# A change to a kernel

A Trainium2 kernel in Tile. Each change is traced through the code before it is run; then its result is given, and at the end why.

## The kernel

This version passes the check below.

~~~python
from contextlib import ExitStack
import concourse.bass as bass
import concourse.tile as tile
from concourse import mybir
from concourse.masks import make_identity
from concourse._compat import with_exitstack
FP = mybir.dt.float32
AF = mybir.ActivationFunctionType
ALU = mybir.AluOpType
P = 128
L = 256
DM = 128
NH = 2
NS = 16
DTR = 8
KC = 4
TB = 512
NSEQ = TB // L
NTT = TB // P
NE = 8
NF = 4
NC = 2
NU = NS // NC * NH
UPE = NU // NE
LAG = 3
EPS = 1e-5
@with_exitstack
def kernel_body(
    ctx: ExitStack,
    tc: tile.TileContext,
    x: bass.AP,
    in_wT: bass.AP,
    conv_w: bass.AP,
    conv_b: bass.AP,
    xp_wT: bass.AP,
    dt_wT: bass.AP,
    dt_b: bass.AP,
    A_log: bass.AP,
    D: bass.AP,
    out_wT: bass.AP,
    g1: bass.AP,
    b1: bass.AP,
    g2: bass.AP,
    b2: bass.AP,
    w1T: bass.AP,
    fb1: bass.AP,
    w2T: bass.AP,
    fb2: bass.AP,
    Wg: bass.AP,
    Wu: bass.AP,
    Wd: bass.AP,
    out: bass.AP,
):
    nc = tc.nc
    NG = x.shape[0] // TB
    xg = x.rearrange("(g c p) d -> g p c d", p=P, c=NTT)
    og = out.rearrange("(g c p) d -> g p c d", p=P, c=NTT)
    const = ctx.enter_context(tc.tile_pool(name="const", bufs=1))
    act = ctx.enter_context(tc.tile_pool(name="act", bufs=2))
    scan = ctx.enter_context(tc.tile_pool(name="scan", bufs=2))
    small = ctx.enter_context(tc.tile_pool(name="small", bufs=4))
    dram = ctx.enter_context(tc.tile_pool(name="dram", bufs=2, space=bass.MemoryType.DRAM))
    ps = ctx.enter_context(tc.tile_pool(name="ps", bufs=5, space=bass.MemoryType.PSUM))
    ps_acc = ctx.enter_context(tc.tile_pool(name="ps_acc", bufs=1, space=bass.MemoryType.PSUM))
    def psum(name):
        return ps.tile([P, TB], FP, tag="ps", name=name)
    def tmp(name):
        return act.tile([P, TB], FP, tag="tmp", bufs=10, name=name)
    def load(name, shape, src):
        t = const.tile(shape, FP, tag=name, name=name)
        nc.scalar.dma_start(out=t, in_=src)
        return t
    def column(name, src, n):
        return load(name, [P, n], src.rearrange("(n p) -> p n", p=P))
    x_tiles = {}
    def load_x(g):
        x_tiles[g] = act.tile([P, NTT, DM], FP, tag="xt", bufs=3, name=f"xt{g}")
        nc.sync.dma_start(out=x_tiles[g], in_=xg[g])
    load_x(0)
    g1_sb = column("g1", g1, 1)
    b1_sb = column("b1", b1, 1)
    inw = load("inw", [P, 2 * NH * P], in_wT)
    cw = load("cw", [P, NH, KC], conv_w.rearrange("(h p) k -> p h k", p=P))
    cb = column("cb", conv_b, NH)
    xpw = load("xpw", [P, NH, DTR + 2 * NS], xp_wT.rearrange("(h p) r -> p h r", p=P))
    dtw = load("dtw", [DTR, NH * P], dt_wT)
    dtb = column("dtb", dt_b, NH)
    A_sb = load("A", [P, NH, NS], A_log.rearrange("(h p) n -> p h n", p=P))
    D_sb = column("D", D, NH)
    outw = load("outw", [P, NH, DM], out_wT.rearrange("(h p) d -> p h d", p=P))
    g2_sb = column("g2", g2, 1)
    b2_sb = column("b2", b2, 1)
    w1 = load("w1", [P, NF * P], w1T)
    fb1_sb = column("fb1", fb1, NF)
    w2 = load("w2", [P, NF, DM], w2T.rearrange("(f p) d -> p f d", p=P))
    fb2_bc = load("fb2", [P, DM], fb2.partition_broadcast(P))
    wg = const.tile([P, NE, NF * P], FP, tag="wg", name="wg")
    wu = const.tile([P, NE, NF * P], FP, tag="wu", name="wu")
    wd = const.tile([P, NE, NF, DM], FP, tag="wd", name="wd")
    def load_expert(e):
        nc.sync.dma_start(out=wg[:, e, :], in_=Wg[e])
        nc.sync.dma_start(out=wu[:, e, :], in_=Wu[e])
        nc.sync.dma_start(out=wd[:, e], in_=Wd[e].rearrange("(f p) d -> p f d", p=P))
    ident = const.tile([P, P], FP, tag="ident", name="ident")
    make_identity(nc, ident)
    mhalf = const.tile([P, NTT], FP, tag="mhalf", name="mhalf")
    nc.gpsimd.memset(mhalf, -0.5)
    nc.scalar.activation(A_sb, A_sb, AF.Exp)
    nc.vector.tensor_scalar(A_sb, A_sb, -1.0, None, ALU.mult)
    nc.vector.tensor_scalar(cw, cw, 0.5, None, ALU.mult)
    nc.vector.tensor_scalar(cb, cb, 0.5, None, ALU.mult)
    def layernorm(src, dst, name):
        st = small.tile([P, NTT, 6], FP, tag="st", name=f"st_{name}")
        mv = small.tile([P, NTT, 2], FP, tag="mv", name=f"mv_{name}")
        for c in range(NTT):
            nc.vector.bn_stats(st[:, c, :], src[:, c, :])
        for c in range(NTT):
            nc.vector.bn_aggr(mv[:, c, :], st[:, c, :])
        ve = small.tile([P, NTT], FP, tag="ve", name=f"ve_{name}")
        nc.vector.tensor_scalar(ve, mv[:, :, 1], EPS, None, ALU.add)
        rs = small.tile([P, NTT], FP, tag="rs", name=f"rs_{name}")
        nc.gpsimd.tensor_tensor(rs, ve, mhalf, ALU.pow)
        for c in range(NTT):
            nc.vector.tensor_scalar(
                dst[:, c, :], src[:, c, :], mv[:, c, 0:1], rs[:, c : c + 1], ALU.subtract, ALU.mult
            )
    def transpose(src, name):
        pt = psum(name)
        for c in range(NTT):
            nc.tensor.transpose(pt[:, bass.ts(c, P)], src[:, c, :], ident)
        return pt
    def as4(t):
        return t.rearrange("p (c d) -> p c d", d=DM)
    state = {}
    def stage_a(g):
        xt = x_tiles[g]
        xh = tmp(f"xh{g}")
        layernorm(xt, as4(xh), f"a{g}")
        pt = transpose(as4(xh), f"pxn{g}")
        xn = tmp(f"xn{g}")
        nc.scalar.activation(xn, pt, AF.Identity, bias=b1_sb[:, 0:1], scale=g1_sb[:, 0:1])
        yield
        xpad = act.tile([P, NH, NSEQ, L + KC - 1], FP, tag="xpad", bufs=1, name=f"xpad{g}")
        nc.gpsimd.memset(xpad[:, :, :, 0 : KC - 1], 0.0)
        xc = act.tile([P, NH, TB], FP, tag="xc", name=f"xc{g}")
        zg = act.tile([P, NH, TB], FP, tag="zg", name=f"zg{g}")
        for h in range(NH):
            pi = psum(f"pi{g}_{h}")
            nc.tensor.matmul(pi, lhsT=inw[:, bass.ts(h, P)], rhs=xn, start=True, stop=True)
            nc.scalar.copy(xpad[:, h, :, KC - 1 :], pi.rearrange("p (b l) -> p b l", b=NSEQ))
            hc = tmp(f"hc{g}_{h}")
            hv = hc.rearrange("p (b l) -> p b l", b=NSEQ)
            nc.vector.tensor_scalar(
                hv, xpad[:, h, :, 0:L], cw[:, h, 0:1], cb[:, h : h + 1], ALU.mult, ALU.add
            )
            for k in range(1, KC):
                nc.vector.scalar_tensor_tensor(
                    hv, xpad[:, h, :, k : k + L], cw[:, h, k : k + 1], hv, ALU.mult, ALU.add
                )
            th = tmp(f"th{g}_{h}")
            nc.scalar.activation(th, hc, AF.Tanh)
            nc.vector.scalar_tensor_tensor(xc[:, h, :], th, 1.0, hc, ALU.add, ALU.mult)
        for h in range(NH):
            pz = psum(f"pz{g}_{h}")
            nc.tensor.matmul(pz, lhsT=inw[:, bass.ts(NH + h, P)], rhs=xn, start=True, stop=True)
            tz = tmp(f"tz{g}_{h}")
            nc.scalar.activation(tz, pz, AF.Tanh, scale=0.5)
            nc.vector.scalar_tensor_tensor(zg[:, h, :], tz, 1.0, pz, ALU.add, ALU.mult)
        yield
        pd = psum(f"pd{g}")
        R = DTR + 2 * NS
        for h in range(NH):
            nc.tensor.matmul(pd[0:R, :], lhsT=xpw[:, h, :], rhs=xc[:, h, :], start=(h == 0), stop=(h == NH - 1))
        dbc = act.tile([R, TB], FP, tag="dbc", bufs=1, name=f"dbc{g}")
        nc.scalar.copy(dbc, pd[0:R, :])
        bc = dram.tile([2 * NS, TB], FP, tag="bc", name=f"bc{g}")
        nc.sync.dma_start(out=bc, in_=dbc[DTR:R, :])
        dt = act.tile([P, NH, TB], FP, tag="dt", name=f"dt{g}")
        u = act.tile([P, NH, TB], FP, tag="u", name=f"u{g}")
        ee = act.tile([P, NH, TB], FP, tag="ee", bufs=1, name=f"ee{g}")
        for h in range(NH):
            pv = psum(f"pv{g}_{h}")
            nc.tensor.matmul(pv, lhsT=dtw[:, bass.ts(h, P)], rhs=dbc[0:DTR, :], start=True, stop=True)
            nc.scalar.activation(ee[:, h, :], pv, AF.Abs, bias=dtb[:, h : h + 1])
            nc.scalar.activation(dt[:, h, :], pv, AF.Relu, bias=dtb[:, h : h + 1])
            nc.scalar.activation(ee[:, h, :], ee[:, h, :], AF.Exp, scale=-1.0)
            ww = tmp(f"ww{g}_{h}")
            nc.vector.tensor_scalar(ww, ee[:, h, :], 1.0, 1.0, ALU.add, ALU.subtract)
            nc.vector.tensor_sub(ww, ee[:, h, :], ww)
            nc.vector.tensor_add(dt[:, h, :], dt[:, h, :], ww)
        nc.scalar.activation(ee, ee, AF.Ln, bias=1.0)
        nc.vector.tensor_add(dt, dt, ee)
        nc.vector.tensor_mul(u, dt, xc)
        state[g] = dict(xc=xc, zg=zg, dt=dt, u=u, bc=bc)
    def unit_front(g, i):
        s = state[g]
        n0, h = (i // NH) * NC, i % NH
        if h == 0:
            for what, r0 in (("B", n0), ("C", NS + n0)):
                t = scan.tile([P, NC, TB], FP, tag=what, name=f"{what}{g}_{i}")
                nc.sync.dma_start(out=t, in_=s["bc"][r0 : r0 + NC, :].partition_broadcast(P))
                s[what, n0] = t
        dA = scan.tile([P, NC, TB], FP, tag="dA", name=f"dA{g}_{i}")
        for j in range(NC):
            nc.scalar.activation(dA[:, j, :], s["dt"][:, h, :], AF.Exp, scale=A_sb[:, h, n0 + j : n0 + j + 1])
        nc.gpsimd.memset(dA.rearrange("p n (b l) -> p (n b) l", l=L)[:, :, 0:1], 0.0)
        dBx = scan.tile([P, NC, TB], FP, tag="dBx", bufs=3, name=f"dBx{g}_{i}")
        nc.gpsimd.tensor_tensor(
            dBx, s["B", n0], s["u"][:, h : h + 1, :].to_broadcast([P, NC, TB]), ALU.mult
        )
        s["dA", i], s["dBx", i] = dA, dBx
    def unit_back(g, i):
        s = state[g]
        n0, h = (i // NH) * NC, i % NH
        dA, dBx = s.pop(("dA", i)), s.pop(("dBx", i))
        if n0 == 0:
            s["y", h] = ps_acc.tile([P, TB], FP, tag=f"y{h}", name=f"y{g}_{h}")
        hs = dBx.rearrange("p n t -> p (n t)")
        nc.vector.tensor_tensor_scan(hs, dA.rearrange("p n t -> p (n t)"), hs, 0.0, ALU.mult, ALU.add)
        nc.vector.tensor_mul(dBx, dBx, s["C", n0])
        for j in range(NC):
            nc.tensor.matmul(
                s["y", h], lhsT=ident, rhs=dBx[:, j, :], start=(n0 + j == 0), stop=(n0 + j == NS - 1)
            )
    def stage_c(g):
        s = state[g]
        xt = x_tiles[g]
        yt = act.tile([P, NH, TB], FP, tag="yt", bufs=1, name=f"yt{g}")
        for h in range(NH):
            nc.vector.scalar_tensor_tensor(
                yt[:, h, :], s["xc"][:, h, :], D_sb[:, h : h + 1], s["y", h], ALU.mult, ALU.add
            )
            nc.gpsimd.tensor_tensor(yt[:, h, :], yt[:, h, :], s["zg"][:, h, :], ALU.mult)
        po = psum(f"po{g}")
        for c in range(NTT):
            for h in range(NH):
                nc.tensor.matmul(
                    po[:, bass.ts(c, P)], lhsT=yt[:, h, bass.ts(c, P)], rhs=outw[:, h, :],
                    start=(h == 0), stop=(h == NH - 1),
                )
        x1 = tmp(f"x1{g}")
        xtf = xt.rearrange("p c d -> p (c d)")
        nc.vector.scalar_tensor_tensor(x1, po, 0.5, xtf, ALU.mult, ALU.add)
        yield
        xh = tmp(f"x1h{g}")
        layernorm(as4(x1), as4(xh), f"b{g}")
        pt = transpose(as4(xh), f"ph{g}")
        h2 = tmp(f"h2{g}")
        nc.scalar.activation(h2, pt, AF.Identity, bias=b2_sb[:, 0:1], scale=g2_sb[:, 0:1])
        res = tmp(f"res{g}")
        nc.gpsimd.tensor_tensor(res, x1, xtf, ALU.add)
        nc.gpsimd.tensor_tensor(
            as4(res), as4(res), fb2_bc[:, :].unsqueeze(1).to_broadcast([P, NTT, DM]), ALU.add
        )
        r = act.tile([P, NF, TB], FP, tag="r", bufs=1, name=f"r{g}")
        for f in range(NF):
            pf = psum(f"pf{g}_{f}")
            nc.tensor.matmul(pf, lhsT=w1[:, bass.ts(f, P)], rhs=h2, start=True, stop=True)
            nc.scalar.activation(r[:, f, :], pf, AF.Relu, bias=fb1_sb[:, f : f + 1])
        yield
        po = psum(f"pff{g}")
        for c in range(NTT):
            for f in range(NF):
                nc.tensor.matmul(
                    po[:, bass.ts(c, P)], lhsT=r[:, f, bass.ts(c, P)], rhs=w2[:, f, :],
                    start=(f == 0), stop=(f == NF - 1),
                )
        nc.vector.tensor_add(res, po, res)
        x2 = act.tile([P, NTT, DM], FP, tag="x2", name=f"x2{g}")
        layernorm(as4(res), x2, f"c{g}")
        pt = transpose(x2, f"px2{g}")
        x2T = act.tile([P, TB], FP, tag="x2T", name=f"x2T{g}")
        nc.scalar.copy(x2T, pt)
        state[g] = dict(x2=x2, x2T=x2T)
    def expert(g, e):
        s = state[g]
        if e == 0:
            s["acc"] = ps_acc.tile([P, TB], FP, tag="acc", name=f"acc{g}")
        hT = [None] * NF
        def up(f):
            pg = psum(f"pg{g}_{e}_{f}")
            nc.tensor.matmul(pg, lhsT=wg[:, e, bass.ts(f, P)], rhs=s["x2T"], start=True, stop=True)
            pu = psum(f"pu{g}_{e}_{f}")
            nc.tensor.matmul(pu, lhsT=wu[:, e, bass.ts(f, P)], rhs=s["x2T"], start=True, stop=True)
            th = act.tile([P, TB], FP, tag="eth", name=f"eth{g}_{e}_{f}")
            nc.scalar.activation(th, pg, AF.Tanh, scale=0.5)
            hT[f] = act.tile([P, TB], FP, tag="hT", bufs=4, name=f"hT{g}_{e}_{f}")
            nc.vector.scalar_tensor_tensor(hT[f], th, 1.0, pg, ALU.add, ALU.mult)
            nc.vector.tensor_mul(hT[f], hT[f], pu)
        def down(f):
            nc.tensor.matmul(
                s["acc"], lhsT=wd[:, e, f, :], rhs=hT[f],
                start=(e == 0 and f == 0), stop=(e == NE - 1 and f == NF - 1),
            )
        up(0)
        for f in range(1, NF):
            up(f)
            down(f - 1)
        down(NF - 1)
    def stage_e(g):
        s = state.pop(g)
        ao = tmp(f"ao{g}")
        nc.scalar.mul(ao, s["acc"], 0.5)
        pt = transpose(as4(ao), f"pao{g}")
        y = tmp(f"fin{g}")
        nc.vector.tensor_add(y, pt, s["x2"].rearrange("p c d -> p (c d)"))
        ot = act.tile([P, NTT, DM], FP, tag="ot", name=f"ot{g}")
        layernorm(as4(y), ot, f"e{g}")
        nc.sync.dma_start(out=og[g], in_=ot)
    for _ in stage_a(0):
        pass
    unit_front(0, 0)
    ahead = iter(())
    behind = iter(())
    for slot in range((NG + 1) * NE + LAG):
        g, i = divmod(slot, NE)
        if g < NG:
            if i == 0:
                behind = stage_c(g - 1) if g > 0 else iter(())
            if i == LAG:
                ahead = stage_a(g + 1) if g + 1 < NG else iter(())
            if i == LAG - 1 and g + 1 < NG:
                load_x(g + 1)
        elif i == 0 and g == NG:
            behind = stage_c(g - 1)
        for k in range(i * UPE, (i + 1) * UPE):
            if g < NG:
                if k + 1 < NU:
                    unit_front(g, k + 1)
                elif g + 1 < NG:
                    for _ in ahead:
                        pass
                    unit_front(g + 1, 0)
                unit_back(g, k)
        if slot < NE:
            load_expert(slot)
        next(behind, None)
        next(ahead, None)
        m, e = divmod(slot - NE - LAG, NE)
        if 0 <= m < NG:
            expert(m, e)
            if e == NE - 1:
                stage_e(m)
def kernel(**inputs):
    import numpy as _np
    import concourse.bacc as _bacc
    import concourse.tile as _tile
    from concourse import mybir as _mybir
    from concourse.bass_utils import run_bass_kernel_spmd as _run
    a = {k: _np.asarray(v) for k, v in inputs.items()}
    B, S, H = a["L0_attn_x"].shape
    arrays = {
        "x": a["L0_attn_x"].reshape(B * S, H),
        "in_wT": a["L0_attn_in_proj_w"].T,
        "conv_w": a["L0_attn_conv_w"][:, 0, :],
        "conv_b": a["L0_attn_conv_b"],
        "xp_wT": a["L0_attn_x_proj_w"].T,
        "dt_wT": a["L0_attn_dt_proj_w"].T,
        "dt_b": a["L0_attn_dt_proj_b"],
        "A_log": a["L0_attn_A_log"],
        "D": a["L0_attn_D"],
        "out_wT": a["L0_attn_out_proj_w"].T,
        "g1": a["L0_attn_ln1_g"],
        "b1": a["L0_attn_ln1_b"],
        "g2": a["L0_attn_ln2_g"],
        "b2": a["L0_attn_ln2_b"],
        "w1T": a["L0_attn_ffn_w1"].T,
        "fb1": a["L0_attn_ffn_b1"],
        "w2T": a["L0_attn_ffn_w2"].T,
        "fb2": a["L0_attn_ffn_b2"],
        "Wg": a["L0_ffn_Wg"],
        "Wu": a["L0_ffn_Wu"],
        "Wd": a["L0_ffn_Wd"],
    }
    arrays = {f"in_{k}_dram": _np.ascontiguousarray(v) for k, v in arrays.items()}
    nc = _bacc.Bacc("TRN2", target_bir_lowering=False, num_devices=1)
    args = [
        nc.dram_tensor(k, v.shape, _mybir.dt.from_np(v.dtype), kind="ExternalInput").ap()
        for k, v in arrays.items()
    ]
    args.append(nc.dram_tensor("out_0_dram", (B * S, H), FP, kind="ExternalOutput").ap())
    with _tile.TileContext(nc) as tc:
        kernel_body(tc, *args)
    r = _run(nc, [arrays], core_ids=[0])
    return _np.asarray(r.results[0]["out_0_dram"]).reshape(B, S, H)
~~~

## The check

Each version is built for the chip and then run in the instruction-level simulator with its race detector on. The run must end, and the outputs must be finite and agree with the reference within bounds. A version can fail by a data race, a semaphore race, a deadlock, NaN or inf, wrong values, a read of memory that it has not written, or a refusal by the build. The simulator fills memory that was never written with NaN and refuses most reads of bytes that still belong to an earlier tile. Tile gives a tile its slot at its first write; tiles of one tag take their slots in the order in which the code first writes them, while other ready work may be reordered; a deadlock over slots is found when the kernel is built. The race detector takes semaphore waits and drains, with what follows from them, as order. Queue order serves between TensorE's matmuls and transposes, except in the row-tile case below; on another engine it does not order a compute instruction's write after an earlier compute instruction's read, whatever the distance. It also counts as data races, when nothing orders them, two engines on one PSUM bank and 32-partition quadrant, reads included; two matmuls from different row tiles of one tiling mode into one bank and quadrant; and two Pool instructions in which different Q7 cores both read or both write the same 16 partitions, the cores being counted from each operand's start partition. A wait on an engine's compute instruction covers its earlier compute instructions. Most reads of SBUF or PSUM bytes last written under another tensor's name are refused, padding included.

## Change 1, to the kernel above

~~~diff
--- before.py
+++ after.py
@@ -20,10 +20,16 @@
 NE = 8
 NF = 4
 NC = 2
-NU = NS // NC * NH
-UPE = NU // NE
-LAG = 3
+NK = NH * NS
+NJ = NE * NF
+AHEAD = 2
+LAG_Y = 2
+LAG_D = 2
+FETCH = 4
+START_A = 15
 EPS = 1e-5
+FAR = 1e28
+SLOW = 1e-25
 @with_exitstack
 def kernel_body(
     ctx: ExitStack,
@@ -57,15 +63,14 @@
     og = out.rearrange("(g c p) d -> g p c d", p=P, c=NTT)
     const = ctx.enter_context(tc.tile_pool(name="const", bufs=1))
     act = ctx.enter_context(tc.tile_pool(name="act", bufs=2))
-    scan = ctx.enter_context(tc.tile_pool(name="scan", bufs=2))
+    scan = ctx.enter_context(tc.tile_pool(name="scan", bufs=3))
     small = ctx.enter_context(tc.tile_pool(name="small", bufs=4))
     dram = ctx.enter_context(tc.tile_pool(name="dram", bufs=2, space=bass.MemoryType.DRAM))
-    ps = ctx.enter_context(tc.tile_pool(name="ps", bufs=5, space=bass.MemoryType.PSUM))
-    ps_acc = ctx.enter_context(tc.tile_pool(name="ps_acc", bufs=1, space=bass.MemoryType.PSUM))
-    def psum(name):
-        return ps.tile([P, TB], FP, tag="ps", name=name)
-    def tmp(name):
-        return act.tile([P, TB], FP, tag="tmp", bufs=10, name=name)
+    ps = ctx.enter_context(tc.tile_pool(name="ps", bufs=1, space=bass.MemoryType.PSUM))
+    def bank(tag, name, bufs=1):
+        return ps.tile([P, TB], FP, tag=tag, bufs=bufs, name=name)
+    def wide(tag, name, bufs):
+        return act.tile([P, TB], FP, tag=tag, bufs=bufs, name=name)
     def load(name, shape, src):
         t = const.tile(shape, FP, tag=name, name=name)
         nc.scalar.dma_start(out=t, in_=src)
@@ -76,6 +81,7 @@
     def load_x(g):
         x_tiles[g] = act.tile([P, NTT, DM], FP, tag="xt", bufs=3, name=f"xt{g}")
         nc.sync.dma_start(out=x_tiles[g], in_=xg[g])
+    ctx.enter_context(tc.manual_schedule())
     load_x(0)
     g1_sb = column("g1", g1, 1)
     b1_sb = column("b1", b1, 1)
@@ -106,10 +112,12 @@
     mhalf = const.tile([P, NTT], FP, tag="mhalf", name="mhalf")
     nc.gpsimd.memset(mhalf, -0.5)
     nc.scalar.activation(A_sb, A_sb, AF.Exp)
-    nc.vector.tensor_scalar(A_sb, A_sb, -1.0, None, ALU.mult)
+    nc.vector.tensor_scalar(A_sb, A_sb, SLOW, -1.0, ALU.max, ALU.mult)
     nc.vector.tensor_scalar(cw, cw, 0.5, None, ALU.mult)
     nc.vector.tensor_scalar(cb, cb, 0.5, None, ALU.mult)
-    def layernorm(src, dst, name):
+    def as4(t):
+        return t.rearrange("p (c d) -> p c d", d=DM)
+    def norm_stats(src, name):
         st = small.tile([P, NTT, 6], FP, tag="st", name=f"st_{name}")
         mv = small.tile([P, NTT, 2], FP, tag="mv", name=f"mv_{name}")
         for c in range(NTT):
@@ -120,227 +128,389 @@
         nc.vector.tensor_scalar(ve, mv[:, :, 1], EPS, None, ALU.add)
         rs = small.tile([P, NTT], FP, tag="rs", name=f"rs_{name}")
         nc.gpsimd.tensor_tensor(rs, ve, mhalf, ALU.pow)
-        for c in range(NTT):
-            nc.vector.tensor_scalar(
-                dst[:, c, :], src[:, c, :], mv[:, c, 0:1], rs[:, c : c + 1], ALU.subtract, ALU.mult
+        return mv, rs
+    def norm_shift(stats, name):
+        mv, rs = stats
+        nb = small.tile([P, NTT], FP, tag="nb", name=f"nb_{name}")
+        nc.vector.scalar_tensor_tensor(nb, mv[:, :, 0], -1.0, rs, ALU.mult, ALU.mult)
+        return rs, nb
+    def norm_apply(src, dst, scale):
+        rs, nb = scale
+        for c in range(NTT):
+            nc.scalar.activation(
+                dst[:, c, :], src[:, c, :], AF.Identity, bias=nb[:, c : c + 1], scale=rs[:, c : c + 1]
             )
     def transpose(src, name):
-        pt = psum(name)
+        pt = bank("pm", name)
         for c in range(NTT):
             nc.tensor.transpose(pt[:, bass.ts(c, P)], src[:, c, :], ident)
         return pt
-    def as4(t):
-        return t.rearrange("p (c d) -> p c d", d=DM)
     state = {}
+    taken = []
+    def take():
+        while taken:
+            yield
+            yield
+        taken.append(True)
     def stage_a(g):
         xt = x_tiles[g]
-        xh = tmp(f"xh{g}")
-        layernorm(xt, as4(xh), f"a{g}")
+        s = state[g] = {}
+        yield
+        stats = norm_stats(xt, f"a{g}")
+        yield
+        yield
+        scale = norm_shift(stats, f"a{g}")
+        yield
+        xh = wide("xh", f"xh{g}", 2)
+        norm_apply(xt, as4(xh), scale)
+        yield
+        yield from take()
         pt = transpose(as4(xh), f"pxn{g}")
-        xn = tmp(f"xn{g}")
+        yield
+        xn = wide("xn", f"xn{g}", 1)
         nc.scalar.activation(xn, pt, AF.Identity, bias=b1_sb[:, 0:1], scale=g1_sb[:, 0:1])
-        yield
-        xpad = act.tile([P, NH, NSEQ, L + KC - 1], FP, tag="xpad", bufs=1, name=f"xpad{g}")
-        nc.gpsimd.memset(xpad[:, :, :, 0 : KC - 1], 0.0)
-        xc = act.tile([P, NH, TB], FP, tag="xc", name=f"xc{g}")
-        zg = act.tile([P, NH, TB], FP, tag="zg", name=f"zg{g}")
+        taken.clear()
+        yield
+        xc = s["xc"] = act.tile([P, NH, TB], FP, tag="xc", name=f"xc{g}")
+        yield from take()
+        pi = bank("pm", f"pi{g}_0")
+        nc.tensor.matmul(pi, lhsT=inw[:, 0:P], rhs=xn, start=True, stop=True)
+        yield
         for h in range(NH):
-            pi = psum(f"pi{g}_{h}")
-            nc.tensor.matmul(pi, lhsT=inw[:, bass.ts(h, P)], rhs=xn, start=True, stop=True)
-            nc.scalar.copy(xpad[:, h, :, KC - 1 :], pi.rearrange("p (b l) -> p b l", b=NSEQ))
-            hc = tmp(f"hc{g}_{h}")
+            hc = wide("hc", f"hc{g}_{h}", 1)
+            nc.scalar.activation(
+                hc, pi, AF.Identity, bias=cb[:, h : h + 1], scale=cw[:, h, KC - 1 : KC]
+            )
+            yield
             hv = hc.rearrange("p (b l) -> p b l", b=NSEQ)
-            nc.vector.tensor_scalar(
-                hv, xpad[:, h, :, 0:L], cw[:, h, 0:1], cb[:, h : h + 1], ALU.mult, ALU.add
-            )
+            pv = pi.rearrange("p (b l) -> p b l", b=NSEQ)
             for k in range(1, KC):
                 nc.vector.scalar_tensor_tensor(
-                    hv, xpad[:, h, :, k : k + L], cw[:, h, k : k + 1], hv, ALU.mult, ALU.add
+                    hv[:, :, k:], pv[:, :, : L - k], cw[:, h, KC - 1 - k : KC - k], hv[:, :, k:],
+                    ALU.mult, ALU.add,
                 )
-            th = tmp(f"th{g}_{h}")
-            nc.scalar.activation(th, hc, AF.Tanh)
-            nc.vector.scalar_tensor_tensor(xc[:, h, :], th, 1.0, hc, ALU.add, ALU.mult)
-        for h in range(NH):
-            pz = psum(f"pz{g}_{h}")
-            nc.tensor.matmul(pz, lhsT=inw[:, bass.ts(NH + h, P)], rhs=xn, start=True, stop=True)
-            tz = tmp(f"tz{g}_{h}")
-            nc.scalar.activation(tz, pz, AF.Tanh, scale=0.5)
-            nc.vector.scalar_tensor_tensor(zg[:, h, :], tz, 1.0, pz, ALU.add, ALU.mult)
-        yield
-        pd = psum(f"pd{g}")
+            yield
+            nc.scalar.activation(pi, hc, AF.Tanh)
+            yield
+            nc.vector.scalar_tensor_tensor(xc[:, h, :], pi, 1.0, hc, ALU.add, ALU.mult)
+            taken.clear()
+            if h == 0:
+                yield from take()
+                pi = bank("pm", f"pi{g}_1")
+                nc.tensor.matmul(pi, lhsT=inw[:, P : 2 * P], rhs=xn, start=True, stop=True)
+                yield
         R = DTR + 2 * NS
+        yield from take()
+        pd = bank("pm", f"pd{g}")
         for h in range(NH):
             nc.tensor.matmul(pd[0:R, :], lhsT=xpw[:, h, :], rhs=xc[:, h, :], start=(h == 0), stop=(h == NH - 1))
+        yield
         dbc = act.tile([R, TB], FP, tag="dbc", bufs=1, name=f"dbc{g}")
         nc.scalar.copy(dbc, pd[0:R, :])
-        bc = dram.tile([2 * NS, TB], FP, tag="bc", name=f"bc{g}")
-        nc.sync.dma_start(out=bc, in_=dbc[DTR:R, :])
-        dt = act.tile([P, NH, TB], FP, tag="dt", name=f"dt{g}")
-        u = act.tile([P, NH, TB], FP, tag="u", name=f"u{g}")
-        ee = act.tile([P, NH, TB], FP, tag="ee", bufs=1, name=f"ee{g}")
+        taken.clear()
+        bc = s["bc"] = dram.tile([2 * NS, TB], FP, tag="bc", name=f"bc{g}")
+        nc.scalar.dma_start(out=bc, in_=dbc[DTR:R, :])
+        yield
+        dt = s["dt"] = act.tile([P, NH, TB], FP, tag="dt", name=f"dt{g}")
+        u = s["u"] = act.tile([P, NH, TB], FP, tag="u", name=f"u{g}")
         for h in range(NH):
-            pv = psum(f"pv{g}_{h}")
+            yield from take()
+            pv = bank("pm", f"pv{g}_{h}")
             nc.tensor.matmul(pv, lhsT=dtw[:, bass.ts(h, P)], rhs=dbc[0:DTR, :], start=True, stop=True)
-            nc.scalar.activation(ee[:, h, :], pv, AF.Abs, bias=dtb[:, h : h + 1])
-            nc.scalar.activation(dt[:, h, :], pv, AF.Relu, bias=dtb[:, h : h + 1])
-            nc.scalar.activation(ee[:, h, :], ee[:, h, :], AF.Exp, scale=-1.0)
-            ww = tmp(f"ww{g}_{h}")
-            nc.vector.tensor_scalar(ww, ee[:, h, :], 1.0, 1.0, ALU.add, ALU.subtract)
-            nc.vector.tensor_sub(ww, ee[:, h, :], ww)
-            nc.vector.tensor_add(dt[:, h, :], dt[:, h, :], ww)
-        nc.scalar.activation(ee, ee, AF.Ln, bias=1.0)
-        nc.vector.tensor_add(dt, dt, ee)
-        nc.vector.tensor_mul(u, dt, xc)
-        state[g] = dict(xc=xc, zg=zg, dt=dt, u=u, bc=bc)
-    def unit_front(g, i):
-        s = state[g]
-        n0, h = (i // NH) * NC, i % NH
+            yield
+            nc.scalar.activation(dt[:, h, :], pv, AF.Identity, bias=dtb[:, h : h + 1])
+            taken.clear()
+            if h == 0:
+                yield
+        nc.scalar.activation(dt, dt, AF.Softplus)
+        yield
+        for h in range(NH):
+            nc.gpsimd.tensor_tensor(u[:, h, :], dt[:, h, :], xc[:, h, :], ALU.mult)
+        nc.gpsimd.memset(dt.rearrange("p h (b l) -> p (h b) l", l=L)[:, :, 0:1], FAR)
+        s["ready"] = True
+        zg = s["zg"] = act.tile([P, NH, TB], FP, tag="zg", name=f"zg{g}")
+        for h in range(NH):
+            yield from take()
+            pz = bank("pm", f"pz{g}_{h}")
+            for c in range(NTT):
+                nc.tensor.matmul(
+                    pz[:, bass.ts(c, P)], lhsT=xn[:, bass.ts(c, P)], rhs=inw[:, bass.ts(NH + h, P)],
+                    start=True, stop=True,
+                )
+            yield
+            tz = wide("tz", f"tz{g}_{h}", 1)
+            nc.scalar.activation(tz, pz, AF.Tanh, scale=0.5)
+            yield
+            nc.vector.scalar_tensor_tensor(zg[:, h, :], tz, 1.0, pz, ALU.add, ALU.mult)
+            taken.clear()
+        yield
+    def fetch(g, k):
+        s = state[g]
+        n0 = k % NS
+        for what, r0 in (("B", n0), ("C", NS + n0)):
+            t = scan.tile([P, NC, TB], FP, tag=what, bufs=3, name=f"{what}{g}_{k}")
+            nc.sync.dma_start(out=t, in_=s["bc"][r0 : r0 + NC, :].partition_broadcast(P))
+            s[what, k // NC] = t
+    def front(g, k):
+        s = state[g]
+        h, n = divmod(k, NS)
+        dA = bank("dA", f"dA{g}_{k}", 2)
+        nc.scalar.activation(dA, s["dt"][:, h, :], AF.Exp, scale=A_sb[:, h, n : n + 1])
+        dBx = scan.tile([P, TB], FP, tag="dBx", bufs=4, name=f"dBx{g}_{k}")
+        nc.gpsimd.tensor_tensor(dBx, s["B", k // NC][:, k % NC, :], s["u"][:, h, :], ALU.mult)
+        s["front", k] = dA, dBx
+    def back(g, k):
+        s = state[g]
+        dA, dBx = s.pop(("front", k))
+        nc.vector.tensor_tensor_scan(dA, dA, dBx, 0.0, ALU.mult, ALU.add)
+        hC = scan.tile([P, TB], FP, tag="hC", bufs=4, name=f"hC{g}_{k}")
+        nc.vector.tensor_mul(hC, dA, s["C", k // NC][:, k % NC, :])
+        s["hC", k] = hC
+    def add_transposed(y, src, first, last):
+        for c in range(NTT):
+            nc.tensor.matmul(
+                y[:, bass.ts(c, P)], lhsT=src[:, bass.ts(c, P)], rhs=ident, is_transpose=True,
+                start=first and c == 0, stop=last and c == NTT - 1, skip_group_check=True,
+            )
+    def skip(g, h):
+        s = state[g]
+        t = s["skip", h] = wide("skip", f"skip{g}_{h}", 1)
+        nc.scalar.activation(t, s["xc"][:, h, :], AF.Copy, scale=D_sb[:, h : h + 1])
+    def sum_states(g, k):
+        s = state[g]
+        h, n = divmod(k, NS)
+        if n == 0:
+            s["y", h] = bank("y", f"y{g}_{h}")
+            add_transposed(s["y", h], s.pop(("skip", h)), True, False)
+        add_transposed(s["y", h], s.pop(("hC", k)), False, n == NS - 1)
+    def gate(g, h):
+        s = state[g]
+        yz = s["yz", h] = wide("yz", f"yz{g}_{h}", 2)
+        nc.vector.tensor_mul(yz, s.pop(("y", h)), s["zg"][:, h, :])
+    def stage_y(g, h):
+        s = state[g]
+        yield
+        yield from take()
+        pt = transpose(as4(s.pop(("yz", h))), f"pyt{g}_{h}")
+        yield
         if h == 0:
-            for what, r0 in (("B", n0), ("C", NS + n0)):
-                t = scan.tile([P, NC, TB], FP, tag=what, name=f"{what}{g}_{i}")
-                nc.sync.dma_start(out=t, in_=s["bc"][r0 : r0 + NC, :].partition_broadcast(P))
-                s[what, n0] = t
-        dA = scan.tile([P, NC, TB], FP, tag="dA", name=f"dA{g}_{i}")
-        for j in range(NC):
-            nc.scalar.activation(dA[:, j, :], s["dt"][:, h, :], AF.Exp, scale=A_sb[:, h, n0 + j : n0 + j + 1])
-        nc.gpsimd.memset(dA.rearrange("p n (b l) -> p (n b) l", l=L)[:, :, 0:1], 0.0)
-        dBx = scan.tile([P, NC, TB], FP, tag="dBx", bufs=3, name=f"dBx{g}_{i}")
-        nc.gpsimd.tensor_tensor(
-            dBx, s["B", n0], s["u"][:, h : h + 1, :].to_broadcast([P, NC, TB]), ALU.mult
-        )
-        s["dA", i], s["dBx", i] = dA, dBx
-    def unit_back(g, i):
-        s = state[g]
-        n0, h = (i // NH) * NC, i % NH
-        dA, dBx = s.pop(("dA", i)), s.pop(("dBx", i))
-        if n0 == 0:
-            s["y", h] = ps_acc.tile([P, TB], FP, tag=f"y{h}", name=f"y{g}_{h}")
-        hs = dBx.rearrange("p n t -> p (n t)")
-        nc.vector.tensor_tensor_scan(hs, dA.rearrange("p n t -> p (n t)"), hs, 0.0, ALU.mult, ALU.add)
-        nc.vector.tensor_mul(dBx, dBx, s["C", n0])
-        for j in range(NC):
-            nc.tensor.matmul(
-                s["y", h], lhsT=ident, rhs=dBx[:, j, :], start=(n0 + j == 0), stop=(n0 + j == NS - 1)
-            )
+            s["yt"] = act.tile([P, NH, TB], FP, tag="yt", bufs=1, name=f"yt{g}")
+        nc.scalar.copy(s["yt"][:, h, :], pt)
+        taken.clear()
+        yield
     def stage_c(g):
         s = state[g]
         xt = x_tiles[g]
-        yt = act.tile([P, NH, TB], FP, tag="yt", bufs=1, name=f"yt{g}")
-        for h in range(NH):
-            nc.vector.scalar_tensor_tensor(
-                yt[:, h, :], s["xc"][:, h, :], D_sb[:, h : h + 1], s["y", h], ALU.mult, ALU.add
-            )
-            nc.gpsimd.tensor_tensor(yt[:, h, :], yt[:, h, :], s["zg"][:, h, :], ALU.mult)
-        po = psum(f"po{g}")
+        xtf = xt.rearrange("p c d -> p (c d)")
+        yield from stage_y(g, 1)
+        yield from take()
+        po = bank("pm", f"po{g}")
         for c in range(NTT):
             for h in range(NH):
                 nc.tensor.matmul(
-                    po[:, bass.ts(c, P)], lhsT=yt[:, h, bass.ts(c, P)], rhs=outw[:, h, :],
+                    po[:, bass.ts(c, P)], lhsT=s["yt"][:, h, bass.ts(c, P)], rhs=outw[:, h, :],
                     start=(h == 0), stop=(h == NH - 1),
                 )
-        x1 = tmp(f"x1{g}")
-        xtf = xt.rearrange("p c d -> p (c d)")
+        yield
+        yield
+        x1 = wide("x1", f"x1{g}", 1)
         nc.vector.scalar_tensor_tensor(x1, po, 0.5, xtf, ALU.mult, ALU.add)
-        yield
-        xh = tmp(f"x1h{g}")
-        layernorm(as4(x1), as4(xh), f"b{g}")
-        pt = transpose(as4(xh), f"ph{g}")
-        h2 = tmp(f"h2{g}")
-        nc.scalar.activation(h2, pt, AF.Identity, bias=b2_sb[:, 0:1], scale=g2_sb[:, 0:1])
-        res = tmp(f"res{g}")
+        taken.clear()
+        stats = norm_stats(as4(x1), f"b{g}")
+        res = wide("res", f"res{g}", 1)
         nc.gpsimd.tensor_tensor(res, x1, xtf, ALU.add)
+        yield
+        yield
+        scale = norm_shift(stats, f"b{g}")
         nc.gpsimd.tensor_tensor(
             as4(res), as4(res), fb2_bc[:, :].unsqueeze(1).to_broadcast([P, NTT, DM]), ALU.add
         )
+        yield
+        xh = wide("xh", f"x1h{g}", 2)
+        norm_apply(as4(x1), as4(xh), scale)
+        yield
+        yield from take()
+        pt = transpose(as4(xh), f"ph{g}")
+        yield
+        h2 = wide("h2", f"h2{g}", 1)
+        nc.scalar.activation(h2, pt, AF.Identity, bias=b2_sb[:, 0:1], scale=g2_sb[:, 0:1])
+        taken.clear()
+        yield
         r = act.tile([P, NF, TB], FP, tag="r", bufs=1, name=f"r{g}")
         for f in range(NF):
-            pf = psum(f"pf{g}_{f}")
+            yield from take()
+            pf = bank("pm", f"pf{g}_{f}")
             nc.tensor.matmul(pf, lhsT=w1[:, bass.ts(f, P)], rhs=h2, start=True, stop=True)
+            yield
             nc.scalar.activation(r[:, f, :], pf, AF.Relu, bias=fb1_sb[:, f : f + 1])
-        yield
-        po = psum(f"pff{g}")
+            taken.clear()
+            yield
+        yield from take()
+        po = bank("pm", f"pff{g}")
         for c in range(NTT):
             for f in range(NF):
                 nc.tensor.matmul(
                     po[:, bass.ts(c, P)], lhsT=r[:, f, bass.ts(c, P)], rhs=w2[:, f, :],
                     start=(f == 0), stop=(f == NF - 1),
                 )
+            if c % 2 == 1:
+                yield
+                yield
         nc.vector.tensor_add(res, po, res)
+        taken.clear()
+        stats = norm_stats(as4(res), f"c{g}")
+        yield
+        yield
+        scale = norm_shift(stats, f"c{g}")
+        yield
         x2 = act.tile([P, NTT, DM], FP, tag="x2", name=f"x2{g}")
-        layernorm(as4(res), x2, f"c{g}")
+        norm_apply(as4(res), x2, scale)
+        yield
+        yield from take()
         pt = transpose(x2, f"px2{g}")
-        x2T = act.tile([P, TB], FP, tag="x2T", name=f"x2T{g}")
+        yield
+        x2T = wide("x2T", f"x2T{g}", 2)
         nc.scalar.copy(x2T, pt)
+        taken.clear()
         state[g] = dict(x2=x2, x2T=x2T)
-    def expert(g, e):
-        s = state[g]
-        if e == 0:
-            s["acc"] = ps_acc.tile([P, TB], FP, tag="acc", name=f"acc{g}")
-        hT = [None] * NF
-        def up(f):
-            pg = psum(f"pg{g}_{e}_{f}")
-            nc.tensor.matmul(pg, lhsT=wg[:, e, bass.ts(f, P)], rhs=s["x2T"], start=True, stop=True)
-            pu = psum(f"pu{g}_{e}_{f}")
-            nc.tensor.matmul(pu, lhsT=wu[:, e, bass.ts(f, P)], rhs=s["x2T"], start=True, stop=True)
-            th = act.tile([P, TB], FP, tag="eth", name=f"eth{g}_{e}_{f}")
-            nc.scalar.activation(th, pg, AF.Tanh, scale=0.5)
-            hT[f] = act.tile([P, TB], FP, tag="hT", bufs=4, name=f"hT{g}_{e}_{f}")
-            nc.vector.scalar_tensor_tensor(hT[f], th, 1.0, pg, ALU.add, ALU.mult)
-            nc.vector.tensor_mul(hT[f], hT[f], pu)
-        def down(f):
-            nc.tensor.matmul(
-                s["acc"], lhsT=wd[:, e, f, :], rhs=hT[f],
-                start=(e == 0 and f == 0), stop=(e == NE - 1 and f == NF - 1),
-            )
-        up(0)
-        for f in range(1, NF):
-            up(f)
-            down(f - 1)
-        down(NF - 1)
+        yield
+    def up(g, j):
+        s = state[g]
+        e, f = divmod(j, NF)
+        pg = bank("pe", f"pg{g}_{j}", 3)
+        nc.tensor.matmul(pg, lhsT=wg[:, e, bass.ts(f, P)], rhs=s["x2T"], start=True, stop=True)
+        pu = bank("pe", f"pu{g}_{j}", 3)
+        nc.tensor.matmul(pu, lhsT=wu[:, e, bass.ts(f, P)], rhs=s["x2T"], start=True, stop=True)
+        th = wide("eth", f"eth{g}_{j}", 2)
+        nc.scalar.activation(th, pg, AF.Tanh, scale=0.5)
+        us = wide("us", f"us{g}_{j}", 3)
+        nc.scalar.copy(us, pu)
+        s["up", j] = pg, th, us
+    def half_gate(g, j):
+        s = state[g]
+        pg, th, us = s.pop(("up", j))
+        v = wide("v", f"v{g}_{j}", 3)
+        nc.vector.scalar_tensor_tensor(v, th, 1.0, pg, ALU.add, ALU.mult)
+        s["v", j] = v, us
+    def hidden(g, j):
+        s = state[g]
+        v, us = s.pop(("v", j))
+        nc.gpsimd.tensor_tensor(v, v, us, ALU.mult)
+        s["h", j] = v
+    def down(g, j):
+        s = state[g]
+        e, f = divmod(j, NF)
+        if j == 0:
+            s["acc"] = bank("acc", f"acc{g}")
+        nc.tensor.matmul(
+            s["acc"], lhsT=wd[:, e, f, :], rhs=s.pop(("h", j)), start=(j == 0), stop=(j == NJ - 1)
+        )
     def stage_e(g):
         s = state.pop(g)
-        ao = tmp(f"ao{g}")
+        ao = wide("ao", f"ao{g}", 1)
         nc.scalar.mul(ao, s["acc"], 0.5)
+        yield
+        yield from take()
         pt = transpose(as4(ao), f"pao{g}")
-        y = tmp(f"fin{g}")
+        yield
+        yield
+        y = wide("fin", f"fin{g}", 1)
         nc.vector.tensor_add(y, pt, s["x2"].rearrange("p c d -> p (c d)"))
+        taken.clear()
+        stats = norm_stats(as4(y), f"e{g}")
+        yield
+        yield
+        scale = norm_shift(stats, f"e{g}")
+        yield
         ot = act.tile([P, NTT, DM], FP, tag="ot", name=f"ot{g}")
-        layernorm(as4(y), ot, f"e{g}")
-        nc.sync.dma_start(out=og[g], in_=ot)
-    for _ in stage_a(0):
-        pass
-    unit_front(0, 0)
-    ahead = iter(())
-    behind = iter(())
-    for slot in range((NG + 1) * NE + LAG):
-        g, i = divmod(slot, NE)
-        if g < NG:
-            if i == 0:
-                behind = stage_c(g - 1) if g > 0 else iter(())
-            if i == LAG:
-                ahead = stage_a(g + 1) if g + 1 < NG else iter(())
-            if i == LAG - 1 and g + 1 < NG:
+        norm_apply(as4(y), ot, scale)
+        nc.scalar.dma_start(out=og[g], in_=ot)
+        yield
+    scans = [(g, k) for g in range(NG) for k in range(NK)]
+    todo = []
+    running = []
+    n_exp = 0
+    def start(stage):
+        running.append(stage)
+    def half():
+        for r in list(running):
+            if next(r, running) is running:
+                running.remove(r)
+    start(stage_a(0))
+    while running and "ready" not in state.get(0, {}):
+        half()
+        half()
+    for e in range(NE):
+        load_expert(e)
+    load_x(1)
+    for k in range(0, FETCH, NC):
+        fetch(0, k)
+    for h in range(1):
+        skip(0, 0)
+    for k in range(AHEAD):
+        front(0, k)
+    t = 0
+    experts_of = None
+    j = 0
+    finished = 0
+    waiting = []
+    pending_y = {}
+    while finished < NG or running:
+        in_scan = t < len(scans)
+        if in_scan:
+            g, k = scans[t]
+            if k == 0 and 0 < g and g + 1 < NG:
                 load_x(g + 1)
-        elif i == 0 and g == NG:
-            behind = stage_c(g - 1)
-        for k in range(i * UPE, (i + 1) * UPE):
-            if g < NG:
-                if k + 1 < NU:
-                    unit_front(g, k + 1)
-                elif g + 1 < NG:
-                    for _ in ahead:
-                        pass
-                    unit_front(g + 1, 0)
-                unit_back(g, k)
-        if slot < NE:
-            load_expert(slot)
-        next(behind, None)
-        next(ahead, None)
-        m, e = divmod(slot - NE - LAG, NE)
-        if 0 <= m < NG:
-            expert(m, e)
-            if e == NE - 1:
-                stage_e(m)
+            if k == START_A and g + 1 < NG:
+                start(stage_a(g + 1))
+            t2 = t + FETCH
+            if t2 < len(scans) and t2 % NC == 0:
+                if "bc" not in state.get(scans[t2][0], {}):
+                    raise ValueError("B and C are fetched before they are made")
+                fetch(*scans[t2])
+        half()
+        if experts_of is None and waiting:
+            experts_of, j = waiting.pop(0), 0
+        m = experts_of
+        if m is not None and j < NJ:
+            up(m, j)
+        b = t - LAG_Y - 1
+        if 0 <= b < len(scans) and scans[b][1] % NS == NS - 1:
+            gb, kb = scans[b]
+            gate(gb, kb // NS)
+            start_now = stage_y(gb, 0) if kb // NS == 0 else stage_c(gb)
+            start(start_now)
+            next(start_now)
+        b = t - LAG_Y
+        if 0 <= b < len(scans):
+            sum_states(*scans[b])
+        if m is not None and 0 <= j - 1 < NJ:
+            hidden(m, j - 1)
+        if in_scan:
+            back(g, k)
+            t2 = t + AHEAD
+            if t2 < len(scans):
+                g2_, k2_ = scans[t2]
+                front(g2_, k2_)
+                if k2_ % NS == NS - 1 and t2 + 1 < len(scans):
+                    g3, k3 = scans[t2 + 1]
+                    skip(g3, k3 // NS)
+        if m is not None and j < NJ:
+            half_gate(m, j)
+        if m is not None and 0 <= j - LAG_D < NJ:
+            down(m, j - LAG_D)
+        half()
+        if m is not None:
+            j += 1
+            if j - LAG_D >= NJ:
+                start(stage_e(m))
+                experts_of = None
+                finished += 1
+        for q in range(NG):
+            if "x2T" in state.get(q, {}) and not state[q].get("queued"):
+                state[q]["queued"] = True
+                waiting.append(q)
+        t += 1
 def kernel(**inputs):
     import numpy as _np
     import concourse.bacc as _bacc
~~~

### Trace

1. The diff, hunk by hunk.
- Constants: `NK`=32, `NJ`=32, `AHEAD`, `LAG_Y`, `LAG_D`=2, `FETCH`=4, `START_A`=15, `FAR`, `SLOW`.
- Pools: one PSUM pool with tags pm(1), dA(2), y(1), pe(3), acc(1); `tmp` becomes per-use `wide` tags.
- `tc.manual_schedule()` is entered; `A_sb` is clamped by `SLOW`.
- Layernorm splits into `norm_stats`, `norm_shift`, `norm_apply` (ScalarE); `take()` is a build-time lock on pm.
- `stage_a`: convolution read from PSUM without `xpad`, Tanh into `pi`, `AF.Softplus`, `FAR` memset into `dt`, token-major `zg`.
- `fetch`, `front`, `back`, `skip`, `sum_states`, `gate`, `stage_y` replace the units; `dA` moves to PSUM; y is summed by transposes.
- The expert splits into `up`, `half_gate`, `hidden`, `down`; new driver loop.

2. PSUM space. Each tile is 512 fp32, one bank: 1+2+1+3+1 = 8 banks, exactly the 8 available.

3. SBUF space per partition, in KiB. const: wg, wu, wd 48; inw 2, w1 2, w2 2, outw 1, dtw 1, ident 0.5, fb2 0.5, small rest under 1: about 58. act: xt 6, xh 4, xn 2, xc 8, hc 2, dbc 2, dt 8, u 8, zg 8, tz 2, skip 2, yz 4, yt 4, x1 2, res 2, h2 2, r 8, x2 4, x2T 4, eth 4, us 6, v 6, ao 2, fin 2, ot 4 = 106. scan: B 12, C 12, dBx 8, hC 8 = 40. Total about 205 plus small. In bytes: 48×1024=49152; const rest 9216 + xpw 320 + A 128 + cw 32 + nine small tiles about 300 = about 10000; act 108544; scan 40960; small 4×(96+32+32+32+32) = 896. Sum about 209550, under about 212,800 by roughly 3.2 KiB. It fits narrowly.

4. Operand legality. Scan: `dA` in PSUM, `dBx` in SBUF, one PSUM input. `tensor_mul(hC, dA, C)`, `gate`, the convolution, `xc`, `zg`, `half_gate`: one PSUM tensor input each. GpSimd touches `u`, `dt`, `dBx`, `v`, `us`, `res`: all SBUF, since `us` is copied out of `pu` first. All PSUM writes from ScalarE and VectorE are fp32. Whether `AF.Softplus` has a table, and whether Copy takes a pointer scale in `skip`, the Trainium skill does not say; the body of `manual_schedule` is not printed.

5. Convolution values. `hc = cw[3]*pi + cb`, then for k=1..3 `hv[:, :, k:] += cw[3-k]*pv[:, :, :L-k]`. The old form weighed x[l+k-3] by cw[k]; shift k has weight cw[3-k]. Equal, per sequence. Tanh overwrites `pi` only after the three VectorE reads, a tracked dependency on that tile.

6. Sequence reset. `u` is formed before the `FAR` memset on `dt`, both on GpSimd, with `u`'s reads written first on the tracked tile `dt`. At column 0 of each sequence dA = exp(A×1e28); |A| ≥ 1e-25 gives exp(≤ -1000) = 0, and for A near -16 the product -1.6e29 is finite. No inf arises.

7. Accumulating transposes into y. Does `start=first and c == 0` leave y right? The Trainium skill's PSUM page states that `first_mm` clears the bits of the whole bank and that a later matmul overwrites where a bit is clear and adds where set; an fp32 transpose sets them. The skip chunk c=0 clears, c=1..3 overwrite, then 16 `hC` passes add. y chunk c is [token, channel]; `zg` is built as `lhsT=xn[:, ts(c)]`, `rhs=inw[...]`, also [token, channel]; `stage_y` transposes back to [channel, token] for `po`. Layouts agree.

8. Build-time readiness of group g+1. `stage_a(g+1)` starts at k=15, two `half()` calls per t. `bc` is needed at t2=32, i.e. k=28, before that t's first half: 26 calls, k=15..27. Count of calls: 1 first yield; 2 stats; 3; 4 shift; 5 apply; 6 transpose; 7 xn; 8 pi0; 9 hc; 10 conv; 11 Tanh; 12 xc and pi1; 13 hc; 14; 15; 16 xc and pd; 17 dbc, `bc`. Without contention 17. Then 18 pv0; 19 dt0; 20 pv1; 21 dt1 and Softplus; 22 `u`, ready. `front(g+1,0)` comes at k=30 after its first half: 31 calls. For g=0 the only rival is `stage_y(0,0)`, started at t=18 (b=15), which holds pm for one or two calls. Margin is enough.

9. Contention for g≥1. `stage_c(g-1)` starts at k=2 (b=31). Calls: n0 at start; 1 transpose; 2 copy; 3 po; 4; 5 x1; 6; 7 shift; 8 apply; 9 transpose; 10 h2; 11–18 pf; 19 pff c0,1; 20; 21 c2,3; 22; 23 add; 24; 25; 26 x2; 27 transpose; 28 x2T. First half after start is k=2's second; call 28 falls at k=16's first half. `stage_a` first takes pm at its call 6, k=17 second half. `stage_e` starts 34 steps after its experts begin; for group 0 experts begin t=49, end t=82, k=18 of group 2, and hold pm three calls. Even delays of a few calls each from `stage_y` and `stage_e` would put `bc` only near call 17+2+4=23 ≤ 26. Experts take 34 steps per 32-step period, so `stage_e` drifts by 2 per group; `x2T` and `x2` have two slots, and a large NG could stretch that lag. NG is not printed.

10. Slot order in the manual schedule. y (1 slot): `sum_states(k=15)` at t=17, `gate` at t=18 precedes `sum_states(k=16)` in that step. skip (1): skip(0,1) written t=13, skip(0,0) read t=2; skip(g+1,0) at k=29, previous read k=18. dA (2): `front(k+2)` follows `back(k)`, which frees its slot. B, C (3): fetch of pair p+2 at t=2p; pair p-1 last read at t=2p-1. hC (4): read two steps later. pe (3): `up(j+1)` needs two slots; pg(j) and pu(j) are last read by `half_gate(j)` and by the copy in `up(j)`, both written in the earlier step. v (3): written j, read by `down` at j+2. acc (1): `stage_e`'s `ao` runs in the first `half()` of the next step, before `down(0)` two steps on.

11. `zg` (2 slots): `gate(g+1,0)` is long after its writing; `gate(g,1)` reads zg(g). xt (3): `load_x(g+1)` at k=0 takes xt(g-2)'s slot, last read in `stage_c(g-2)`. pm readers all precede `taken.clear()`. `state[g]` replacement happens after the last y use. `yt` (1): first written after k=18, previous `po` read k≈4.

12. Weighing. No certain fault appears. Possible ones, in order of meeting: a build refusal over Softplus, the pointer-scaled Copy or the narrow SBUF margin; then a slot cycle from expert drift with large NG. The riskiest new access is the accumulating transpose into y, closed by `start=first and c == 0` on the skip term. The forecast is a pass, with refusal the main alternative.

Verdict before the run: it passes the check (chance of passing: 57 in 100).

### Result

The version passed the check. It also gave the right result on a Trainium2 chip.

## Why change 1 passed

A near version produced NaN or inf:

~~~text
NonfiniteError: dt.float32@dt0_178_set:[[1024, 128], [1, 512]]_scaled_and_biased has 256 nonfinite elements, 0.390625%
~~~

From that version to this one:

~~~diff
--- before.py
+++ after.py
@@ -29,6 +29,6 @@
 START_A = 15
 EPS = 1e-5
-FAR = 3e38
-SLOW = 1e-30
+FAR = 1e28
+SLOW = 1e-25
 @with_exitstack
 def kernel_body(
~~~

The fragile place is the new sequence reset. The old kernel zeroed column 0 of `dA` with a memset. This change removes it and relies on `nc.gpsimd.memset(dt...[:, :, 0:1], FAR)`, so that `nc.scalar.activation(dA, s["dt"][:, h, :], AF.Exp, scale=A_sb[...])` underflows to 0 there.

The product `FAR × A` must be large enough to give 0 and small enough to stay finite in fp32 (about 3.4e38). With `FAR = 1e28` it stays finite for |A| below about 3.4e10, and the clamp `SLOW = 1e-25` keeps it at -1000 or lower.

The near version had `FAR = 3e38`, which overflows once |A| exceeds about 1.13. Its message names `dt0`'s `_scaled_and_biased` value over 128 × 512 elements. The 256 nonfinite elements are 128 partitions × 2 sequence starts, and 256/65536 = 0.390625%, exactly the memset columns. The instruction is the Exp in `front`, the only activation that reads a 512-column slice of `dt`; `SLOW` only guards small |A|.

The deciding rule comes from the message: a nonfinite scaled input stops the run. The Trainium skill's ScalarE page states that exp of −Inf gives 0, so the near version might have been harmless on a chip (not run).

The trace in hindsight. Step 6 decided it: it bounded `FAR × A` on both sides, the risk the near version shows. Its "A near -16" was a guess, as `A_log` is not printed; the margin to 3.4e10 covers it. Step 7 closed the PSUM accumulation.

Step 3's "nine small tiles about 300" holds: g1, b1, cb, dtb, D, g2, b2, fb1 and mhalf, each padded to 32 bytes, make 288. 

Steps 4 and 9 rested on the unprinted `manual_schedule` and NG. The pass settles Softplus, the pointer-scaled Copy, SBUF fit and expert drift for these inputs; the chip run confirms the values.

To carry over. When a change replaces an explicit zeroing with a large sentinel fed through an activation's scale, compute sentinel × scale at both ends of the scale's range: it must underflow the function and stay finite in fp32.
